# A change to a kernel

A Trainium2 kernel in Tile for eight cores. Each change is traced through the code before it is run; then its result is given, and at the end why.

## The inputs

From the reference program:

~~~python
kernel_name = 'mk_recurrent_d1_jaxref_r8_3e0b0f'
~~~

The reference program's inputs, by name, type and shape, before any split over the cores:

~~~text
L0_attn_x: bfloat16 [8, 512, 128]
L0_attn_Wq: bfloat16 [128, 128]
L0_attn_Wk: bfloat16 [128, 128]
L0_attn_Wv: bfloat16 [128, 128]
L0_attn_Wo: bfloat16 [128, 128]
L0_attn_compressibility: bfloat16 [16, 1, 1]
L0_attn_phase_threshold: bfloat16 [16, 1, 1]
L0_ffn_norm1_w: bfloat16 [128]
L0_ffn_norm2_w: bfloat16 [128]
L0_ffn_wq: bfloat16 [128, 128]
L0_ffn_wk: bfloat16 [128, 128]
L0_ffn_wv: bfloat16 [128, 128]
L0_ffn_wo: bfloat16 [128, 128]
L0_ffn_router_w: bfloat16 [128, 8]
L0_ffn_sh_gate: bfloat16 [128, 256]
L0_ffn_sh_up: bfloat16 [128, 256]
L0_ffn_sh_down: bfloat16 [256, 128]
L0_ffn_e_gate: bfloat16 [8, 128, 256]
L0_ffn_e_up: bfloat16 [8, 128, 256]
L0_ffn_e_down: bfloat16 [8, 256, 128]
~~~

## The kernel

This version passes the check below.

~~~python
import numpy as np
import ml_dtypes
import concourse.bass as bass
import concourse.tile as tile
from concourse import mybir
F32 = mybir.dt.float32
BF = mybir.dt.bfloat16
F16 = mybir.dt.float16
AF = mybir.ActivationFunctionType
OP = mybir.AluOpType
AX = mybir.AxisListType
RSQ8 = 8.0**-0.5
SHIFT = -141.0
LIM_MAX = 127000.0
LIM_MEAN = 1100.0
def input_shard_spec():
    return {"L0_attn_x": (("core_a", "core_b", "hbm"), None, None)}
def _consts():
    p = np.arange(128)
    ident = np.eye(128, dtype=np.float32)
    causal = (p[:, None] <= p[None, :]).astype(np.float32)
    oneB = np.stack([(p % 4 == 3) & (p % 32 < 8), SHIFT * (p % 32 == 3)], axis=1).astype(np.float32)
    maskA = (((p[:, None] % 32) // 16 == np.arange(2)[None, :]) & (p[:, None] % 16 < 8)).astype(np.float32)
    oneA = (((p[:, None] % 32) // 16 == np.arange(2)[None, :]) & (p[:, None] % 16 == 8)).astype(np.float32)
    iota = np.tile(np.arange(8, dtype=np.float32)[None, :], (128, 1))
    selA = np.zeros((16, 2, 128), np.float32)
    for g in range(2):
        for pp in range(128):
            selA[4 * (pp // 32) + 2 * g + (pp % 32) // 16, g, pp] = 1.0
    rowA = np.stack([p % 16 < 8, p % 16 == 8] * 2, axis=1)
    f32 = np.concatenate([oneB, maskA, oneA, iota, rowA, ident], axis=1).astype(np.float32)
    selE = np.zeros((8, 8, 128), np.float32)
    for e in range(8):
        selE[e, e, :] = 1.0
    hsel = (4 * (p // 32) + p % 4)[:, None] == np.arange(16)[None, :]
    bf = np.concatenate([ident, causal, causal, hsel], axis=1)
    b16 = ml_dtypes.bfloat16
    return f32, selA.reshape(16, 256), bf.astype(b16), selE.reshape(8, 1024).astype(b16)
def kernel(tc, ins, outs):
    nc = tc.nc
    out = outs[0]
    cf_np, sA_np, cb_np, sE_np = _consts()
    cf_d = nc.inline_tensor(cf_np, name="consts_f")
    sA_d = nc.inline_tensor(sA_np, name="consts_sa")
    cb_d = nc.inline_tensor(cb_np, name="consts_b")
    sE_d = nc.inline_tensor(sE_np, name="consts_se")
    I = {k[3:]: v[tuple(slice(None) for _ in v.shape)] for k, v in ins.items()}
    with (
        tc.sbuf_pool(name="cst", bufs=1) as cst,
        tc.sbuf_pool(name="wrk", bufs=2) as wrk,
        tc.psum_pool(name="pss", bufs=3) as pss,
        tc.psum_pool(name="psa", bufs=1) as psa,
    ):
        def sb(name, shape, dt=F32):
            return cst.tile(list(shape), dt, name=name)
        def ps2(dt=F32):
            return pss.tile([128, 2, 512 if dt == F32 else 1024], dt, tag="s", name="s")
        def bankof(tag, shape=(128, 512), dt=F32):
            return psa.tile(list(shape), dt, tag=tag, name=tag)
        x = sb("x", [128, 4, 128], BF)
        nc.sync.dma_start(out=x[:], in_=I["attn_x"][0].rearrange("(p t) d -> p t d", t=4))
        cb = sb("cb", cb_np.shape, BF)
        nc.scalar.dma_start(out=cb[:], in_=cb_d[:, :])
        wA = sb("wA", [128, 4, 128], BF)
        small = sb("small", [128, 4], BF)
        nc.scalar.dma_start(out=small[0:16, 2:3], in_=I["attn_compressibility"].rearrange("h a b -> h (a b)"))
        nc.sync.dma_start(out=wA[:, 0, :], in_=I["attn_Wq"][:, :])
        nc.scalar.dma_start(out=small[0:16, 3:4], in_=I["attn_phase_threshold"].rearrange("h a b -> h (a b)"))
        nc.sync.dma_start(out=wA[:, 1, :], in_=I["attn_Wk"][:, :])
        nc.scalar.preload_act_table_set("natural_log_exp_and_others")
        selA = sb("selA", [16, 256])
        nc.sync.dma_start(out=selA[:], in_=sA_d[:, :])
        cf = sb("cf", cf_np.shape)
        nc.sync.dma_start(out=cf[:], in_=cf_d[:, :])
        wB = sb("wB", [128, 4, 128], BF)
        nc.gpsimd.dma_start(out=wA[:, 2, :], in_=I["attn_Wv"][:, :])
        nc.gpsimd.dma_start(out=wB[:, 0, :], in_=I["ffn_wq"][:, :])
        nc.sync.dma_start(out=wB[:, 1, :], in_=I["ffn_wk"][:, :])
        nc.sync.dma_start(out=small[:, 0:1], in_=I["ffn_norm1_w"].unsqueeze(1))
        nc.sync.dma_start(out=wB[:, 2, :], in_=I["ffn_wv"][:, :])
        nc.sync.dma_start(out=wA[:, 3, :], in_=I["attn_Wo"][:, :])
        nc.sync.dma_start(out=wB[:, 3, :], in_=I["ffn_wo"][:, :])
        nc.sync.dma_start(out=small[:, 1:2], in_=I["ffn_norm2_w"].unsqueeze(1))
        rw = sb("rw", [128, 8], BF)
        nc.sync.dma_start(out=rw[:], in_=I["ffn_router_w"][:, :])
        selE = sb("selE", [8, 1024], BF)
        nc.sync.dma_start(out=selE[:], in_=sE_d[:, :])
        gw = sb("gw", [128, 9, 256], BF)
        uw = sb("uw", [128, 9, 256], BF)
        dw = sb("dw", [128, 9, 2, 128], BF)
        nc.sync.dma_start(out=gw[:, 8, :], in_=I["ffn_sh_gate"][:, :])
        nc.sync.dma_start(out=uw[:, 8, :], in_=I["ffn_sh_up"][:, :])
        nc.sync.dma_start(out=dw[:, 8], in_=I["ffn_sh_down"].rearrange("(f p) d -> p f d", p=128))
        oneB, qshift, maskA, oneA, iota = cf[:, 0:1], cf[:, 1:2], cf[:, 2:4], cf[:, 4:6], cf[:, 6:14]
        rowA, identf = cf[:, 14:18], cf[:, 18:146]
        identb, causal, hsel = cb[:, 0:128], cb[:, 128:384], cb[:, 384:400]
        mhalf = sb("mhalf", [128, 2])
        nc.gpsimd.memset(mhalf[:], -0.5)
        wqA = sb("wqA", [128, 2, 128], BF)
        wkA = sb("wkA", [128, 2, 128], BF)
        nc.gpsimd.memset(wqA[:].bitcast(F32), 0.0)
        nc.gpsimd.memset(wkA[:].bitcast(F32), 0.0)
        qkB = sb("qkB", [128, 2, 4, 512], BF)
        wqk = sb("wqk", [128, 2, 4, 8, 4], BF)
        vA = sb("vA", [128, 16, 2, 96], BF)
        vB = sb("vB", [128, 16, 2, 96], F16)
        for v in (vA, vB):
            nc.gpsimd.memset(v[:, :, :, 16:48].bitcast(F32), 0.0)
            for mh in range(2):
                nc.gpsimd.memset(v[:, :, mh, :].rearrange("p a (m c) -> p a m c", c=48)[:, :, :, 8:16], 1.0)
        prologue = tc.manual_schedule()
        prologue.__enter__()
        st = sb("st", [128, 4, 6])
        mv = sb("mv", [128, 4, 2])
        for t in range(4):
            nc.vector.bn_stats(st[:, t, :], x[:, t, :])
        for t in range(4):
            nc.vector.bn_aggr(mv[:, t, :], st[:, t, :])
        vv = sb("vv", [128, 2, 4])
        nc.vector.tensor_scalar(vv[:, 0, :], mv[:, :, 1], 1e-5, None, op0=OP.add)
        nc.vector.tensor_scalar(vv[:, 1, :], mv[:, :, 1], 1.0 + 1e-6, 1e-11, op0=OP.mult, op1=OP.add)
        lv, rr, sv = sb("lv", [128, 2, 4]), sb("rr", [128, 2, 4]), sb("sv", [16, 8])
        nc.scalar.activation(lv[:], vv[:], AF.Ln)
        nc.scalar.activation(sv[:, 0:1], small[0:16, 2:3], AF.Abs)
        nc.scalar.activation(rr[:], lv[:], AF.Exp, scale=-0.5)
        nc.scalar.activation(sv[:, 1:2], sv[:, 0:1], AF.Exp, scale=-1.0)
        nc.scalar.activation(sv[:, 2:3], sv[:, 1:2], AF.Ln, bias=1.0)
        rA, rB = rr[:, 0, :], rr[:, 1, :]
        xn = sb("xn", [128, 4, 128], BF)
        hn = sb("hn", [128, 4, 128])
        xn32 = sb("xn32", [128, 4, 128])
        def xn_op(t):
            nc.vector.tensor_scalar(xn[:, t, :], x[:, t, :], mv[:, t, 0:1], rA[:, t : t + 1], op0=OP.subtract, op1=OP.mult)
        xn_op(0)
        xn_op(1)
        nc.vector.tensor_scalar(sv[:, 3:4], small[0:16, 2:3], 0.0, 1e-6, op0=OP.max, op1=OP.add)
        nc.vector.tensor_tensor(sv[:, 4:5], sv[:, 2:3], sv[:, 3:4], op=OP.add)
        xn_op(2)
        nc.vector.reciprocal(sv[:, 5:6], sv[:, 4:5])
        xn_op(3)
        nc.vector.tensor_scalar(sv[:, 6:7], sv[:, 5:6], RSQ8, None, op0=OP.mult)
        nc.vector.scalar_tensor_tensor(sv[:, 7:8], small[0:16, 3:4], -1.0, sv[:, 5:6], op0=OP.mult, op1=OP.mult)
        for t in range(4):
            nc.vector.tensor_scalar(hn[:, t, :], x[:, t, :], mv[:, t, 0:1], rB[:, t : t + 1], op0=OP.subtract, op1=OP.mult)
        ptw = ps2(BF)
        for n in range(2):
            nc.tensor.transpose(ptw[:, 0, 128 * n : 128 * n + 128], wA[:, n, :], identb)
        for n, dst in enumerate((wqA, wkA)):
            src = ptw[:, 0, 128 * n : 128 * n + 128].rearrange("p (i g c) -> p g i c", i=4, g=2)
            for g in range(2):
                d = dst[:, g, :].rearrange("p (c s) -> p c s", s=16)[:, :, 0:8]
                nc.scalar.activation(d, src[:, g].rearrange("p i (b d) -> p i b d", b=2), AF.Copy)
        pxt = ps2(BF)
        for t in range(4):
            nc.tensor.transpose(pxt[:, 0, 128 * t : 128 * t + 128], xn[:, t, :], identb)
        xT = sb("xT", [128, 512], BF)
        nc.scalar.activation(xT[:].rearrange("c (p t) -> c t p", t=4), pxt[:, 0, 0:512].rearrange("c (t p) -> c t p", t=4), AF.Copy)
        psc = ps2()
        for g in range(2):
            nc.tensor.matmul(psc[:, 0, 2 * g : 2 * g + 2], lhsT=selA[:, 128 * g : 128 * g + 128], rhs=sv[:, 6:8], start=True, stop=True)
        sbA = sb("sbA", [128, 4])
        nc.vector.tensor_tensor(sbA[:], psc[:, 0, 0:4], rowA, op=OP.mult)
        nc.scalar.preload_act_table_set("sigmoid_and_others")
        nrm = sb("nrm", [128, 2])
        nc.gpsimd.tensor_copy(nrm[:, 0:1], small[:, 0:1])
        for n in range(2):
            nc.gpsimd.tensor_copy(wqk[:, n], wB[:, n, :].rearrange("p (i m d) -> p i d m", i=4, m=4))
        nc.gpsimd.tensor_copy(qkB[:, 0].rearrange("p m q -> p (m q)"), qshift.broadcast_to([128, 2048]))
        nc.gpsimd.tensor_copy(qkB[:, 1].rearrange("p m q -> p (m q)"), oneB.broadcast_to([128, 2048]))
        prologue.__exit__(None, None, None)
        qA = sb("qA", [128, 2, 512], BF)
        kA = sb("kA", [128, 4, 512], BF)
        def projA_k(g, b, pk):
            nc.vector.tensor_scalar(kA[:, 2 * g + b, :], pk[:], maskA[:, b : b + 1], oneA[:, b : b + 1], op0=OP.mult, op1=OP.add)
        def projA_k(g, b, pk):
            nc.vector.tensor_scalar(kA[:, 2 * g + b, :], pk, maskA[:, b : b + 1], oneA[:, b : b + 1], op0=OP.mult, op1=OP.add)
        def projA(g):
            pq = bankof("accB")[:]
            pk = ps2()[:, 0, :] if g == 0 else bankof("accA")[:]
            nc.tensor.matmul(pq, lhsT=wqA[:, g, :], rhs=xT[:], start=True, stop=True)
            nc.tensor.matmul(pk, lhsT=wkA[:, g, :], rhs=xT[:], start=True, stop=True)
            nc.vector.tensor_scalar(qA[:, g, :], pq, sbA[:, 2 * g : 2 * g + 1], sbA[:, 2 * g + 1 : 2 * g + 2], op0=OP.mult, op1=OP.add)
            if g == 0:
                nc.scalar.activation(kA[:, 0, :], pk, AF.Identity, bias=oneA[:, 0:1], scale=maskA[:, 0:1])
                return pk
            projA_k(g, 0, pk)
            projA_k(g, 1, pk)
        wvo = sb("wvo", [128, 2, 128], BF)
        hT = sb("hT", [128, 512], BF)
        hL = sb("hL", [128, 512], BF)
        qk2 = sb("qk2", [128, 2, 2, 512], BF)
        def wv_prep(tag):
            ptv = bankof(tag, (128, 1024), BF)
            for n in range(2):
                nc.tensor.transpose(ptv[:, 128 * n : 128 * n + 128], wA[:, 2 + n, :], identb)
            nc.vector.tensor_copy(wvo[:].rearrange("p n c -> p (n c)"), ptv[:, 0:256])
        def h_prep(tag):
            pht = bankof(tag)
            for t in range(4):
                nc.tensor.transpose(pht[:, 128 * t : 128 * t + 128], hn[:, t, :], identf)
            nc.vector.tensor_scalar(hT[:], pht[:], nrm[:, 0:1], None, op0=OP.mult)
            nc.vector.scalar_tensor_tensor(hL[:], pht[:], nrm[:, 0:1], hT[:], op0=OP.mult, op1=OP.subtract)
        def vproj(dst, parts, w, tag):
            pv = bankof(tag)
            for t in range(4):
                for n, lhs in enumerate(parts):
                    nc.tensor.matmul(pv[:, 128 * t : 128 * t + 128], lhsT=lhs[:, 128 * t : 128 * t + 128], rhs=w, start=n == 0, stop=n == len(parts) - 1)
            src = pv[:].rearrange("p (a h m c) -> p a h m c", a=16, h=2, m=2)
            for mh in range(2):
                d = dst[:, :, mh, :].rearrange("p a (m c) -> p a m c", c=48)[:, :, :, 0:8]
                nc.vector.tensor_copy(d, src[:, :, mh])
        def projB(n, tag):
            pq = bankof(tag)
            w = wqk[:, n].rearrange("p i d m -> p (i d m)")
            nc.tensor.matmul(pq[:], lhsT=w, rhs=hT[:], start=True, stop=False)
            nc.tensor.matmul(pq[:], lhsT=w, rhs=hL[:], start=False, stop=True)
            if n == 0:
                nc.vector.tensor_copy(qk2[:, n, 0, :], pq[:])
            else:
                nc.vector.tensor_scalar(qk2[:, n, 0, :], pq[:], 1.0, 0.0, op0=OP.mult, op1=OP.add, accum_out=gd[:, 0:1])
            nc.gpsimd.tensor_tensor(sq[:, n, :], qk2[:, n, 0, :], qk2[:, n, 0, :], op=OP.mult)
            nc.vector.tensor_tensor(qk2[:, n, 1, :], pq[:], qk2[:, n, 0, :], op=OP.subtract)
            scr = tc.dram_tile([2, 128, 512], BF, name=f"scr{n}")
            nc.sync.dma_start(out=scr.rearrange("a p q -> p a q"), in_=qk2[:, n])
            scrs[n] = scr
        scrs = {}
        def spread():
            for n in range(2):
                for r, part in enumerate(((0, 0, 1), (0, 1, 0))[n]):
                    dst = qkB[:].rearrange("(j r) n m q -> j r n (m q)", r=4)[:, r, n]
                    nc.sync.dma_start(out=dst, in_=scrs[n][part].rearrange("(j m) q -> j (m q)", m=4))
        def expert_loads():
            for h in range(2):
                es = slice(4 * h, 4 * h + 4)
                nc.sync.dma_start(out=gw[:, es, :], in_=I["ffn_e_gate"][es].rearrange("e d f -> d e f"))
                nc.sync.dma_start(out=uw[:, es, :], in_=I["ffn_e_up"][es].rearrange("e d f -> d e f"))
                nc.sync.dma_start(
                    out=dw[:, es].rearrange("p e f d -> p (e f) d"),
                    in_=I["ffn_e_down"][es].rearrange("e (f p) d -> p (e f) d", p=128),
                )
        sq = sb("sq", [128, 2, 512], BF)
        gd = sb("gd", [128, 1])
        km = sb("km", [128, 1], BF)
        gh = sb("gh", [16, 8])
        flag = sb("flag", [1, 1], mybir.dt.int32)
        def guard_norms():
            nc.vector.scalar_tensor_tensor(km[:], gd[:], 512.0**-2, gd[:], op0=OP.mult, op1=OP.mult)
            for n, tag in enumerate(("accB", "accA")):
                pn = bankof(tag)
                nc.tensor.matmul(pn[0:16, :], lhsT=hsel, rhs=sq[:, n, :], start=True, stop=True)
                nc.vector.reduce_max(gh[:, n : n + 1], pn[0:16], axis=AX.X)
            pm = bankof("accB")
            nc.tensor.matmul(pm[0:16, 0:1], lhsT=hsel, rhs=km[:], start=True, stop=True)
            nc.vector.scalar_tensor_tensor(gh[:, 2:3], pm[0:16, 0:1], LIM_MAX / LIM_MEAN, gh[:, 1:2], op0=OP.mult, op1=OP.max)
            nc.vector.tensor_tensor(gh[:, 3:4], gh[:, 2:3], gh[:, 0:1], op=OP.mult)
            nc.vector.tensor_scalar(gh[:, 4:5], gh[:, 3:4], LIM_MAX, None, op0=OP.is_gt)
        def guard_flag():
            pf = bankof("accB")
            nc.tensor.matmul(pf[0:1, 0:1], lhsT=gh[:, 4:5], rhs=gh[:, 4:5], start=True, stop=True)
            nc.vector.tensor_copy(flag[:], pf[0:1, 0:1])
        def guard():
            eng = (mybir.EngineType.PE, mybir.EngineType.DVE, mybir.EngineType.SP)
            bad = nc.values_load(flag[0:1, 0:1], engines=eng, min_val=0, max_val=16)
            with tc.If(bad > 0):
                Mx = sb("Mx", [128, 4, 4, 4])
                for m in range(4):
                    for qt in range(4):
                        for p in range(2):
                            ps = ps2()
                            for j in range(2):
                                r = slice(32 * (2 * p + j), 32 * (2 * p + j) + 32)
                                nc.tensor.matmul(ps[:, j, :], lhsT=qkB[r, 0, m, 128 * qt : 128 * qt + 128], rhs=qkB[r, 1, m, :], start=True, stop=True)
                            nc.vector.reduce_max(Mx[:, qt, m, 2 * p : 2 * p + 2], ps[:], axis=AX.X)
                Mb = sb("Mb", [128, 2, 4, 16], BF)
                mv_ = Mx[:].rearrange("p t m i -> p t (m i)")
                nc.vector.tensor_scalar(mv_, mv_, -1.0, SHIFT, op0=OP.mult, op1=OP.add)
                nc.vector.tensor_copy(Mb[:, 0], mv_)
                nc.vector.tensor_tensor(Mb[:, 1], mv_, Mb[:, 0], op=OP.subtract)
                Mt = sb("Mt", [16, 2, 512], BF)
                for n in range(2):
                    pt = ps2(BF)
                    for qt in range(4):
                        nc.tensor.transpose(pt[0:16, 0, 128 * qt : 128 * qt + 128], Mb[:, n, qt, :], identb)
                    nc.vector.tensor_copy(Mt[:, n, :], pt[0:16, 0, 0:512])
                for n in range(2):
                    for m in range(4):
                        nc.sync.dma_start(out=qkB[:].rearrange("(i s) n m q -> i s n m q", s=32)[:, 3 + 4 * n, 0, m, :], in_=Mt[4 * m : 4 * m + 4, n, :])
        acc = {}
        def bank(key, tag):
            if key not in acc:
                acc[key] = bankof(tag)
            return acc[key]
        def vsl(v, kt, i, m):
            return v[:, kt * 4 + i, m // 2, 32 * (m % 2) : 32 * (m % 2) + 32]
        def s_B(hf, m, kp, p):
            ps = ps2()
            for k in range(2):
                kt = 2 * kp + k
                for j in range(2):
                    i = 2 * p + j
                    r = slice(32 * i, 32 * i + 32)
                    nc.tensor.matmul(ps[:, j, 256 * k : 256 * k + 256], lhsT=qkB[r, 1, m, 128 * kt : 128 * kt + 128], rhs=qkB[r, 0, m, 256 * hf : 256 * hf + 256], start=True, stop=True)
            return ps
        def act_B(hf, m, kp, p, ps):
            P = wrk.tile([128, 2, 2, 256], BF, tag="PB", name="PB", bufs=5)
            nc.scalar.activation(P[:].rearrange("p a b c -> p (a b c)"), ps[:].rearrange("p a b -> p (a b)"), AF.Exp, scale=RSQ8)
            return P
        def av_B(hf, m, kp, Ps):
            X = bank(("B", hf), "accB")
            for k in range(2):
                kt = 2 * kp + k
                first, last = (m % 2 == 0 and kt == 0), (m % 2 == 1 and kt == 3)
                for i in range(4):
                    nc.tensor.matmul(X[32 * i : 32 * i + 32, 256 * (m // 2) : 256 * (m // 2) + 256], lhsT=vsl(vB, kt, i, m), rhs=Ps[i // 2][:, i % 2, k, :], start=first, stop=last, skip_group_check=True)
        A_N = (512, 512, 256)
        A_D = (128, 256, 128)
        A_P = (((0, 0, 0, 512),), ((3, 0, 384, 128), (1, 128, 128, 384)), ((2, 0, 256, 256),))
        def s_A(m, p, kind):
            ps = ps2()
            for kt, c, q0, nq in A_P[kind]:
                for j in range(2):
                    i = 2 * p + j
                    r = slice(32 * i, 32 * i + 32)
                    nc.tensor.matmul(ps[:, j, c : c + nq], lhsT=kA[r, m, 128 * kt : 128 * kt + 128], rhs=qA[r, m // 2, q0 : q0 + nq], start=True, stop=True)
            return ps
        def act_A(m, p, kind, ps):
            n = A_N[kind]
            T = wrk.tile([128, 2, 256 if n == 256 else 512], F32, tag=f"T{n}", name="T", bufs=5 if n == 256 else 10)
            nc.scalar.activation(T[:, :, 0:n], ps[:, :, 0:n], AF.Sigmoid, scale=2.0)
            return T
        pool_n = (4, 5, 10, 11)
        def dve_A(m, p, kind, T, pool):
            n, nd = A_N[kind], A_D[kind]
            P = wrk.tile([128, 2, 512], BF, tag="PA", name="PA", bufs=12)
            if pool:
                U = wrk.tile([128, 2, 256], F32, tag="U", name="U", bufs=1)
                nc.gpsimd.tensor_tensor(U[:], T[:], T[:], op=OP.mult)
                nc.gpsimd.tensor_tensor(P[:, :, 0:n], U[:], T[:], op=OP.subtract)
            else:
                nc.vector.scalar_tensor_tensor(P[:, :, 0:n], T[:, :, 0:n], -1.0, T[:, :, 0:n], op0=OP.add, op1=OP.mult)
            mk = causal[:, 0:nd].unsqueeze(1).broadcast_to([128, 2, nd])
            nc.gpsimd.tensor_tensor(P[:, :, 0:nd], P[:, :, 0:nd], mk, op=OP.mult)
            return P
        def av_A(m, p, kind, P):
            X = bank(("A", m // 2), "accA")
            for kt, c, q0, nq in A_P[kind]:
                first = m % 2 == 0 and kt == 0
                last = m % 2 == 1 and kt == 2
                for j in range(2):
                    i = 2 * p + j
                    nc.tensor.matmul(X[32 * i : 32 * i + 32, q0 : q0 + nq], lhsT=vsl(vA, kt, i, m), rhs=P[:, j, c : c + nq], start=first, stop=last, skip_group_check=True)
        ZA = sb("ZA", [128, 16, 32], F16)
        sA = sb("sA", [128, 512])
        def finish_A(mh):
            X = bank(("A", mh), "accA")
            TX = wrk.tile([128, 16, 2, 16], F32, tag="TX", name="TX", bufs=2)
            nc.vector.transpose(TX[:].rearrange("p a b c -> p (a b c)"), X[:])
            rd = wrk.tile([128, 16, 2], F32, tag="rd", name="rd", bufs=2)
            nc.vector.tensor_scalar(rd[:], TX[:, :, :, 8], -2.5e-7, None, op0=OP.add)
            nc.vector.reciprocal(rd[:], rd[:])
            zz = ZA[:].rearrange("p a (h m d) -> p a h m d", h=2, m=2)[:, :, mh]
            nc.vector.tensor_tensor(zz, TX[:, :, :, 0:8], rd[:].unsqueeze(3).broadcast_to([128, 16, 2, 8]), op=OP.mult)
        ctxA = sb("ctxA", [128, 512], F16)
        def ctx_A():
            nc.vector.transpose(ctxA[:], ZA[:].rearrange("p a b -> p (a b)"))
        def post_A():
            cv = ctxA[:].rearrange("c (p t) -> c t p", t=4)
            pa = ps2()
            for t in range(4):
                nc.tensor.matmul(pa[:, 0, 128 * t : 128 * t + 128], lhsT=cv[:, t, :], rhs=wvo[:, 1, :], start=True, stop=True)
            nc.scalar.activation(sA[:], pa[:, 0, :], AF.Copy)
        X2 = sb("X2", [128, 512])
        h2b = sb("h2b", [128, 512], BF)
        xe = sb("xe", [128, 8, 256], BF)
        cw = sb("cw", [128, 2, 8])
        def chain(hf):
            def pb(dt=F32):
                if hf == 0:
                    return ps2(dt)[:, 0, :]
                return bankof("accB", (128, 512) if dt == F32 else (128, 1024), dt)[:]
            def w(name, shape, dt=F32):
                return wrk.tile(list(shape), dt, tag=name, name=name, bufs=2)
            hs = slice(256 * hf, 256 * hf + 256)
            cs = [slice(256 * hf + 128 * t, 256 * hf + 128 * t + 128) for t in range(2)]
            ctx, X = w("ctxB", [128, 256], F16), bank(("B", hf), "accB")
            TX = w("TXB", [128, 2, 8, 2, 16])
            nc.vector.transpose(TX[:].rearrange("p h a b c -> p (h a b c)"), X[:])
            rd = w("rdB", [128, 2, 8, 2])
            nc.vector.reciprocal(rd[:], TX[:, :, :, :, 8])
            Z = w("ZB", [128, 8, 32], F16)
            for mh in range(2):
                zz = Z[:].rearrange("p a (h m d) -> p a h m d", h=2, m=2)[:, :, mh]
                nc.vector.tensor_tensor(zz, TX[:, mh, :, :, 0:8], rd[:, mh].unsqueeze(3).broadcast_to([128, 8, 2, 8]), op=OP.mult)
            nc.vector.transpose(ctx[:], Z[:].rearrange("p a b -> p (a b)"))
            yield
            px = pb()
            for t in range(2):
                nc.tensor.matmul(px[:, 128 * t : 128 * t + 128], lhsT=ctx[:, 128 * t : 128 * t + 128], rhs=wB[:, 3, :], start=True, stop=True)
            nc.vector.tensor_tensor(X2[:, hs], px[:, 0:256], xn32[:].rearrange("p t d -> p (t d)")[:, hs], op=OP.add)
            ms, junk, r2 = w("ms", [128, 2]), w("junk", [128, 256]), w("r2", [128, 2])
            for t in range(2):
                jt = junk[:, 128 * t : 128 * t + 128]
                if hf == 0:
                    nc.vector.scalar_tensor_tensor(jt, X2[:, cs[t]], 1.0 / 128, X2[:, cs[t]], op0=OP.mult, op1=OP.mult, accum_out=ms[:, t : t + 1])
                else:
                    nc.scalar.activation(jt, X2[:, cs[t]], AF.Square, scale=128.0**-0.5, accum_out=ms[:, t : t + 1])
            nc.vector.tensor_scalar(ms[:], ms[:], 1e-6, None, op0=OP.add)
            nc.gpsimd.tensor_tensor(r2[:], ms[:], mhalf[:], op=OP.pow)
            yield
            h2 = w("h2", [128, 256])
            for t in range(2):
                c = slice(128 * t, 128 * t + 128)
                if hf == 0:
                    nc.vector.tensor_scalar(h2[:, c], X2[:, cs[t]], r2[:, t : t + 1], None, op0=OP.mult)
                else:
                    nc.scalar.activation(h2[:, c], X2[:, cs[t]], AF.Copy, scale=r2[:, t : t + 1])
            yield
            ph2 = pb()
            for t in range(2):
                c = slice(128 * t, 128 * t + 128)
                nc.tensor.transpose(ph2[:, c], h2[:, c], identf)
            h2l = w("h2l", [128, 256], BF)
            if hf == 0:
                nc.vector.tensor_scalar(h2b[:, hs], ph2[:, 0:256], nrm[:, 1:2], None, op0=OP.mult)
            else:
                nc.scalar.activation(h2b[:, hs], ph2[:, 0:256], AF.Copy, scale=nrm[:, 1:2])
            nc.vector.scalar_tensor_tensor(h2l[:], ph2[:, 0:256], nrm[:, 1:2], h2b[:, hs], op0=OP.mult, op1=OP.subtract)
            yield
            pl = pb()[:, 0:16].rearrange("p (t e) -> p t e", t=2)
            for t in range(2):
                nc.tensor.matmul(pl[:, t, :], lhsT=h2b[:, cs[t]], rhs=rw[:], start=True, stop=False)
                nc.tensor.matmul(pl[:, t, :], lhsT=h2l[:, 128 * t : 128 * t + 128], rhs=rw[:], start=False, stop=True)
            lg, mx, ix = w("lg", [128, 2, 8]), w("mx", [128, 2, 8]), w("ix", [128, 2, 8], mybir.dt.uint32)
            nc.vector.tensor_copy(lg[:], pl)
            for t in range(2):
                nc.vector.max(mx[:, t, :], lg[:, t, :])
            ee, th = w("ee", [128, 2, 8]), w("th", [128, 2, 8])
            nc.vector.tensor_tensor(ee[:], mx[:], mx[:, :, 0:1].broadcast_to([128, 2, 8]), op=OP.subtract)
            yield
            nc.scalar.activation(th[:], ee[:], AF.Tanh, scale=0.5)
            for t in range(2):
                nc.vector.max_index(ix[:, t, :], mx[:, t, :], lg[:, t, :])
            ixf = w("ixf", [128, 2, 2])
            nc.vector.tensor_copy(ixf[:], ix[:, :, 0:2])
            oh = w("oh", [128, 2, 2, 8])
            io = iota.unsqueeze(1).broadcast_to([128, 2, 8])
            for k in range(2):
                nc.vector.tensor_tensor(oh[:, k], io, ixf[:, :, k : k + 1].broadcast_to([128, 2, 8]), op=OP.is_equal)
            yield
            om, sm, dd, u = w("om", [128, 2, 8]), w("sm", [128, 2]), w("dd", [128, 2]), w("u", [128, 2])
            nc.vector.tensor_scalar(om[:], th[:], -1.0, 1.0, op0=OP.mult, op1=OP.add)
            nc.vector.reciprocal(om[:], om[:])
            nc.vector.scalar_tensor_tensor(om[:], th[:], 1.0, om[:], op0=OP.add, op1=OP.mult)
            nc.vector.reduce_sum(sm[:], om[:], axis=AX.X)
            nc.vector.reciprocal(sm[:], sm[:])
            nc.vector.scalar_tensor_tensor(dd[:], om[:, :, 1], -1.0, sm[:], op0=OP.add, op1=OP.mult)
            yield
            nc.scalar.activation(u[:], dd[:], AF.Tanh, scale=-0.5)
            yield
            w12 = w("w12", [128, 2, 2])
            nc.vector.tensor_scalar(w12[:, :, 0], u[:], 0.5, 0.5, op0=OP.mult, op1=OP.add)
            nc.vector.tensor_scalar(w12[:, :, 1], u[:], -0.5, 0.5, op0=OP.mult, op1=OP.add)
            for k in range(2):
                nc.vector.tensor_tensor(oh[:, k], oh[:, k], w12[:, :, k : k + 1].broadcast_to([128, 2, 8]), op=OP.mult)
            if hf == 1:
                nc.vector.tensor_tensor(cw[:], oh[:, 0], oh[:, 1], op=OP.add)
                return
            cmb = w("cmb", [128, 2, 8], BF)
            nc.vector.tensor_tensor(cmb[:], oh[:, 0], oh[:, 1], op=OP.add)
            yield
            pct, cT = pb(BF), w("cT", [8, 256], BF)
            for t in range(2):
                nc.tensor.transpose(pct[0:8, 128 * t : 128 * t + 128], cmb[:, t, :], identb)
            nc.vector.tensor_copy(cT[:], pct[0:8, 0:256])
            for g in range(2):
                yield
                pc = ps2()
                for k in range(4):
                    e = 4 * g + k
                    nc.tensor.matmul(pc[:, k // 2, 256 * (k % 2) : 256 * (k % 2) + 256], lhsT=selE[:, 128 * e : 128 * e + 128], rhs=cT[:], start=True, stop=True)
                pcv = pc[:].rearrange("p a (b n) -> p (a b) n", b=2)
                nc.vector.tensor_tensor(xe[:, 4 * g : 4 * g + 4, :], pcv, h2b[:, hs].unsqueeze(1).broadcast_to([128, 4, 256]), op=OP.mult)
        every = [sb(f"every{h}", [128, 8, 256], BF) for h in range(2)]
        mine = [sb(f"mine{h}", [128, 256], BF) for h in range(2)]
        eorder = [8] + list(range(8))
        xf = x[:].rearrange("p t d -> p (t d)")
        ov = out.rearrange("r (p t) d -> p r t d", t=4)
        units = []
        units += [("A", m, p, kind) for m in range(4) for kind in range(3) for p in range(2)]
        for g in range(2):
            units += [("B", g, m, kp, p) for m in range(4) for kp in range(2) for p in range(2)]
        with tc.manual_schedule():
            pk0 = projA(0)
            h_prep("accA")
            projA_k(0, 1, pk0)
            todo = {}
            def at(step, f, *a):
                todo.setdefault(step, []).append((f, a))
            def pool_misc():
                nc.gpsimd.tensor_copy(nrm[:, 1:2], small[:, 1:2])
                for t in range(4):
                    nc.gpsimd.tensor_scalar(xn32[:, t, :], x[:, t, :], mv[:, t, 0:1], rA[:, t : t + 1], op0=OP.subtract, op1=OP.mult)
            ch = [chain(0), chain(1)]
            def step_chain(hf):
                next(ch[hf], None)
            def stt(n):
                state["P", n] = dve_A(*units[n][1:], state.pop(("T", n)), n in pool_n)
            def flush_A(n0):
                for n in (n0, n0 + 1):
                    av_A(*units[n][1:], state.pop(("P", n)))
            at(30, pool_misc)
            at(-1, projB, 0, "accB")
            at(1, projB, 1, "accA")
            at(1, spread)
            at(3, projA, 1)
            at(5, vproj, vB, (hT, hL), wB[:, 2, :], "accA")
            at(6, wv_prep, "accB")
            at(8, guard_norms)
            at(9, vproj, vA, (xT,), wvo[:, 0, :], "accA")
            at(11, guard_flag)
            dve_n = [n for n in range(24) if n not in pool_n]
            for n, stp in zip(dve_n, (9, 10, 12, 13, 15, 16, 18, 19, 21, 22, 23, 24, 25, 26, 28, 29, 31, 32, 34, 35)):
                at(stp, stt, n)
            for n in pool_n:
                at(n + 1, stt, n)
            at(13, guard)
            at(13, expert_loads)
            for k, stp in enumerate((14, 17, 17, 21, 24, 24, 27, 29, 30, 33, 36, 38)):
                at(stp, flush_A, 2 * k)
            at(25, finish_A, 0)
            at(39, finish_A, 1)
            for stp in (42, 44, 46, 47, 48, 49, 50, 51, 52, 53, 54, 55):
                at(stp, step_chain, 0)
            at(45, ctx_A)
            state = {}
            def s_of(n):
                if n < len(units) and n not in state:
                    u = units[n]
                    state[n] = (s_A if u[0] == "A" else s_B)(*u[1:])
            s_of(0)
            s_of(1)
            for f, a in todo.pop(-1):
                f(*a)
            for n in range(len(units)):
                s_of(n + 2)
                u = units[n]
                if u[0] == "A":
                    state["T", n] = act_A(*u[1:], state.pop(n))
                else:
                    state["P", n] = act_B(*u[1:], state.pop(n))
                    if u[4]:
                        at(n + 1, av_B, *u[1:4], (state.pop(("P", n - 1)), state.pop(("P", n))))
                for f, a in sorted(todo.pop(n, []), key=lambda z: z[0] is not av_B):
                    f(*a)
            for k in sorted(todo):
                for f, a in todo[k]:
                    f(*a)
            with tc.collective(replica_groups=[list(range(8))], shared_outs=[every[0][:], every[1][:]], sems=2) as cc:
                def down(hf, py, hh, e, first, last):
                    for f in range(2):
                        for tt in range(2):
                            nc.tensor.matmul(py[:, 128 * tt : 128 * tt + 128], lhsT=hh[:, 256 * f + 128 * tt : 256 * f + 128 * tt + 128], rhs=dw[:, e, f, :], start=first and f == 0 and tt == 0, stop=last and f == 1, skip_group_check=True)
                def final(hf, fin):
                    hs = slice(256 * hf, 256 * hf + 256)
                    gg = wrk.tile([128, 256], F32, tag="gg", name="gg")
                    nc.scalar.activation(gg[:], fin[:], AF.Silu)
                    eng = (nc.gpsimd, nc.vector)[hf]
                    eng.tensor_tensor(gg[:], gg[:], sA[:, hs], op=OP.mult)
                    eng.tensor_tensor(mine[hf][:], gg[:], xf[:, hs], op=OP.add)
                    cc.remote_dma_broadcast_einops(every[hf][:], mine[hf][:], remote_sem=cc.sems[hf], repeat="R p f -> S p R f")
                fin = [wrk.tile([128, 256], F32, tag=f"fin{h}", name=f"fin{h}", bufs=1) for h in range(2)]
                def gu(k):
                    hf, n = divmod(k, 9)
                    e = eorder[n]
                    hs = slice(256 * hf, 256 * hf + 256)
                    pr = ps2()
                    pg, pu = pr[:, 0, :], pr[:, 1, :]
                    src = xe[:, e, :] if e < 8 and hf == 0 else h2b[:, hs]
                    for f in range(2):
                        nc.tensor.matmul(pg[:, 256 * f : 256 * f + 256], lhsT=gw[:, e, 128 * f : 128 * f + 128], rhs=h2b[:, hs], start=True, stop=True)
                    for f in range(2):
                        nc.tensor.matmul(pu[:, 256 * f : 256 * f + 256], lhsT=uw[:, e, 128 * f : 128 * f + 128], rhs=src, start=True, stop=True)
                    sg = wrk.tile([128, 512], BF, tag="sg", name="sg", bufs=4)
                    nc.scalar.activation(sg[:], pg, AF.Silu)
                    return pu, sg
                def mul(pu, sg):
                    hh = wrk.tile([128, 512], BF, tag="hh", name="hh", bufs=4)
                    nc.vector.tensor_tensor(hh[:], pu, sg[:], op=OP.mult)
                    return hh
                py0 = bankof("accA")
                def dn(k, hh):
                    hf, n = divmod(k, 9)
                    e = eorder[n]
                    if hf == 0:
                        down(0, py0, hh, e, n == 0, n == 8)
                        if n == 8:
                            nc.vector.tensor_tensor(fin[0][:], py0[:, 0:256], X2[:, 0:256], op=OP.add)
                            final(0, fin[0])
                        return
                    py = bankof("accB" if n % 2 == 0 else "accA")
                    down(1, py, hh, e, True, True)
                    if n == 0:
                        nc.vector.tensor_tensor(fin[1][:], py[:, 0:256], X2[:, 256:512], op=OP.add)
                    elif n in (1, 3, 5, 7):
                        ys = wrk.tile([128, 256], F32, tag="ys", name="ys", bufs=3)
                        for t in range(2):
                            nc.scalar.activation(ys[:, 128 * t : 128 * t + 128], py[:, 128 * t : 128 * t + 128], AF.Copy, scale=cw[:, t, e : e + 1])
                        if n == 1:
                            nc.gpsimd.tensor_copy(fin1b[:], ys[:])
                        else:
                            nc.gpsimd.tensor_tensor(fin1b[:], fin1b[:], ys[:], op=OP.add)
                    else:
                        for t in range(2):
                            c = slice(128 * t, 128 * t + 128)
                            nc.vector.scalar_tensor_tensor(fin[1][:, c], py[:, c], cw[:, t, e : e + 1], fin[1][:, c], op0=OP.mult, op1=OP.add)
                        if n == 8:
                            nc.vector.tensor_tensor(fin[1][:], fin[1][:], fin1b[:], op=OP.add)
                            final(1, fin[1])
                fin1b = wrk.tile([128, 256], F32, tag="fin1b", name="fin1b", bufs=1)
                step_chain(1)
                chain_at = {1: 1, 2: 1, 4: 1, 5: 1, 6: 1, 7: 1, 8: 1, 9: 1}
                live, hhs = {}, {}
                for k in range(18 + 2):
                    if k < 18:
                        live[k] = gu(k)
                    if 0 <= k - 2 < 18:
                        dn(k - 2, hhs.pop(k - 2))
                    for _ in range(chain_at.get(k, 0)):
                        step_chain(1)
                    if k == 4:
                        post_A()
                    if k < 18:
                        hhs[k] = mul(*live.pop(k))
                for hf in range(2):
                    cc.wait_inc(cc.sems[hf], 16, acquire=[every[hf][:]])
                    for q in range(2):
                        (nc.sync, nc.scalar)[q].dma_start(out=ov[:, 4 * q : 4 * q + 4, 2 * hf : 2 * hf + 2, :], in_=every[hf][:, 4 * q : 4 * q + 4, :].rearrange("p r (t d) -> p r t d", t=2))
~~~

## The check

Each version is built for the chip and then run in the instruction-level simulator with its race detector on. The run must end, and the outputs must be finite and agree with the reference within bounds. A version can fail by a data race, a semaphore race, a deadlock, NaN or inf, wrong values, a read of memory that it has not written, or a refusal by the build. The simulator fills memory that was never written with NaN and refuses most reads of bytes that still belong to an earlier tile. Tile gives a tile its slot at its first write; tiles of one tag take their slots in the order in which the code first writes them, while other ready work may be reordered; a deadlock over slots is found when the kernel is built.

## Change 1, to the kernel above

~~~diff
--- before.py
+++ after.py
@@ -18,7 +18,7 @@
 def _consts():
     p = np.arange(128)
     ident = np.eye(128, dtype=np.float32)
-    causal = (p[:, None] <= p[None, :]).astype(np.float32)
+    causal = np.where(p[:, None] <= p[None, :], 0.0, -1e30).astype(np.float32)
     oneB = np.stack([(p % 4 == 3) & (p % 32 < 8), SHIFT * (p % 32 == 3)], axis=1).astype(np.float32)
     maskA = (((p[:, None] % 32) // 16 == np.arange(2)[None, :]) & (p[:, None] % 16 < 8)).astype(np.float32)
     oneA = (((p[:, None] % 32) // 16 == np.arange(2)[None, :]) & (p[:, None] % 16 == 8)).astype(np.float32)
@@ -94,6 +94,8 @@
         oneB, qshift, maskA, oneA, iota = cf[:, 0:1], cf[:, 1:2], cf[:, 2:4], cf[:, 4:6], cf[:, 6:14]
         rowA, identf = cf[:, 14:18], cf[:, 18:146]
         identb, causal, hsel = cb[:, 0:128], cb[:, 128:384], cb[:, 384:400]
+        zero = sb("zero", [128, 512], BF)
+        nc.gpsimd.memset(zero[:].bitcast(F32), 0.0)
         mhalf = sb("mhalf", [128, 2])
         nc.gpsimd.memset(mhalf[:], -0.5)
         wqA = sb("wqA", [128, 2, 128], BF)
@@ -142,6 +144,11 @@
         nc.vector.scalar_tensor_tensor(sv[:, 7:8], small[0:16, 3:4], -1.0, sv[:, 5:6], op0=OP.mult, op1=OP.mult)
         for t in range(4):
             nc.vector.tensor_scalar(hn[:, t, :], x[:, t, :], mv[:, t, 0:1], rB[:, t : t + 1], op0=OP.subtract, op1=OP.mult)
+        idle = bankof("accB")
+        def warm(n):
+            for _ in range(n):
+                nc.tensor.matmul(idle[:], lhsT=zero[:, 0:128], rhs=zero[:], start=True, stop=True)
+        warm(3)
         ptw = ps2(BF)
         for n in range(2):
             nc.tensor.transpose(ptw[:, 0, 128 * n : 128 * n + 128], wA[:, n, :], identb)
@@ -152,12 +159,14 @@
                 nc.scalar.activation(d, src[:, g].rearrange("p i (b d) -> p i b d", b=2), AF.Copy)
         pxt = ps2(BF)
         for t in range(4):
+            warm((2, 0, 1, 0)[t])
             nc.tensor.transpose(pxt[:, 0, 128 * t : 128 * t + 128], xn[:, t, :], identb)
         xT = sb("xT", [128, 512], BF)
         nc.scalar.activation(xT[:].rearrange("c (p t) -> c t p", t=4), pxt[:, 0, 0:512].rearrange("c (t p) -> c t p", t=4), AF.Copy)
         psc = ps2()
         for g in range(2):
             nc.tensor.matmul(psc[:, 0, 2 * g : 2 * g + 2], lhsT=selA[:, 128 * g : 128 * g + 128], rhs=sv[:, 6:8], start=True, stop=True)
+        warm(2)
         sbA = sb("sbA", [128, 4])
         nc.vector.tensor_tensor(sbA[:], psc[:, 0, 0:4], rowA, op=OP.mult)
         nc.scalar.preload_act_table_set("sigmoid_and_others")
@@ -249,6 +258,7 @@
                 pn = bankof(tag)
                 nc.tensor.matmul(pn[0:16, :], lhsT=hsel, rhs=sq[:, n, :], start=True, stop=True)
                 nc.vector.reduce_max(gh[:, n : n + 1], pn[0:16], axis=AX.X)
+        def guard_sums():
             pm = bankof("accB")
             nc.tensor.matmul(pm[0:16, 0:1], lhsT=hsel, rhs=km[:], start=True, stop=True)
             nc.vector.scalar_tensor_tensor(gh[:, 2:3], pm[0:16, 0:1], LIM_MAX / LIM_MEAN, gh[:, 1:2], op0=OP.mult, op1=OP.max)
@@ -321,25 +331,26 @@
                 for j in range(2):
                     i = 2 * p + j
                     r = slice(32 * i, 32 * i + 32)
-                    nc.tensor.matmul(ps[:, j, c : c + nq], lhsT=kA[r, m, 128 * kt : 128 * kt + 128], rhs=qA[r, m // 2, q0 : q0 + nq], start=True, stop=True)
+                    nc.tensor.matmul(ps[:, j, c : c + nq], lhsT=kA[r, m, 128 * kt : 128 * kt + 128], rhs=qA[r, m // 2, q0 : q0 + nq], start=c == 0, stop=False, skip_group_check=True)
+            nd = A_D[kind]
+            for j in range(2):
+                nc.tensor.matmul(ps[:, j, 0:nd], lhsT=identb, rhs=causal[:, 0:nd], start=False, stop=True, skip_group_check=True)
             return ps
         def act_A(m, p, kind, ps):
             n = A_N[kind]
-            T = wrk.tile([128, 2, 256 if n == 256 else 512], F32, tag=f"T{n}", name="T", bufs=5 if n == 256 else 10)
+            T = wrk.tile([128, 2, 256 if n == 256 else 512], F32, tag=f"T{n}", name="T", bufs=4 if n == 256 else 11)
             nc.scalar.activation(T[:, :, 0:n], ps[:, :, 0:n], AF.Sigmoid, scale=2.0)
             return T
-        pool_n = (4, 5, 10, 11)
+        pool_n = (4, 5, 10, 11, 16, 17, 22, 23)
         def dve_A(m, p, kind, T, pool):
-            n, nd = A_N[kind], A_D[kind]
-            P = wrk.tile([128, 2, 512], BF, tag="PA", name="PA", bufs=12)
+            n = A_N[kind]
+            P = wrk.tile([128, 2, 512], BF, tag="PA", name="PA", bufs=11)
             if pool:
                 U = wrk.tile([128, 2, 256], F32, tag="U", name="U", bufs=1)
                 nc.gpsimd.tensor_tensor(U[:], T[:], T[:], op=OP.mult)
                 nc.gpsimd.tensor_tensor(P[:, :, 0:n], U[:], T[:], op=OP.subtract)
             else:
                 nc.vector.scalar_tensor_tensor(P[:, :, 0:n], T[:, :, 0:n], -1.0, T[:, :, 0:n], op0=OP.add, op1=OP.mult)
-            mk = causal[:, 0:nd].unsqueeze(1).broadcast_to([128, 2, nd])
-            nc.gpsimd.tensor_tensor(P[:, :, 0:nd], P[:, :, 0:nd], mk, op=OP.mult)
             return P
         def av_A(m, p, kind, P):
             X = bank(("A", m // 2), "accA")
@@ -513,25 +524,26 @@
             at(1, projB, 1, "accA")
             at(1, spread)
             at(3, projA, 1)
-            at(5, vproj, vB, (hT, hL), wB[:, 2, :], "accA")
-            at(6, wv_prep, "accB")
+            at(6, vproj, vB, (hT, hL), wB[:, 2, :], "accB")
+            at(7, wv_prep, "accA")
             at(8, guard_norms)
-            at(9, vproj, vA, (xT,), wvo[:, 0, :], "accA")
-            at(11, guard_flag)
+            at(10, guard_sums)
+            at(11, vproj, vA, (xT,), wvo[:, 0, :], "accA")
+            at(12, guard_flag)
             dve_n = [n for n in range(24) if n not in pool_n]
-            for n, stp in zip(dve_n, (9, 10, 12, 13, 15, 16, 18, 19, 21, 22, 23, 24, 25, 26, 28, 29, 31, 32, 34, 35)):
+            for n, stp in zip(dve_n, (13, 14, 15, 16, 18, 19, 20, 22, 23, 24, 25, 26, 28, 29, 31, 32)):
                 at(stp, stt, n)
             for n in pool_n:
                 at(n + 1, stt, n)
             at(13, guard)
             at(13, expert_loads)
-            for k, stp in enumerate((14, 17, 17, 21, 24, 24, 27, 29, 30, 33, 36, 38)):
+            for k, stp in enumerate((17, 19, 19, 22, 25, 25, 27, 29, 29, 32, 35, 35)):
                 at(stp, flush_A, 2 * k)
-            at(25, finish_A, 0)
-            at(39, finish_A, 1)
+            at(26, finish_A, 0)
+            at(36, finish_A, 1)
             for stp in (42, 44, 46, 47, 48, 49, 50, 51, 52, 53, 54, 55):
                 at(stp, step_chain, 0)
-            at(45, ctx_A)
+            at(38, ctx_A)
             state = {}
             def s_of(n):
                 if n < len(units) and n not in state:
~~~

### Trace

1. The hunks, in order.
- `_consts`: `causal` becomes 0 / -1e30, additive, still stored twice in `cb`.
- `zero` [128,512] BF, memset on GpSimd.
- `idle` on tag accB, and `warm` matmuls at four places in the prologue.
- `guard_sums` is split out of `guard_norms`.
- `s_A`: `start=c == 0`, `stop=False`, plus identity matmuls over columns 0:nd of both banks of `ps`.
- T512 goes 10→11, T256 5→4, PA 12→11. `pool_n` takes all kind 2 units. The GpSimd mask multiply goes.
- Steps and acc tags are rescheduled.

2. Mask values. The mask matmul has `lhsT=identb`, so out[p,q] = causal[p,q], with p the key and q the query. Every non-identity product is a zero times a finite number (-1e30 is finite in bf16), so no NaN arises. A masked score becomes about -1e30, and Sigmoid with scale 2 gives 0. Then (T-1)*T = 0 on VectorE, and T*T-T = 0 on GpSimd. That equals the old multiply by 0; unmasked scores gain 0.

3. Mask columns.
- Kind 0: kt 0 at c 0, q from 0, nd 128: diagonal block.
- Kind 1: kt 3 at c 0 with q 384..511, then kt 1 at c 128 with q from 128. nd 256 covers both diagonals with the doubled `causal`.
- Kind 2: kt 2 at c 0, q from 256, nd 128.

All diagonals are covered and nothing else is.

4. Do the accumulate bits behave? In kind 1 the c=0 matmul starts and clears the bits of its whole bank over all four quadrants, then sets columns 0:128. The c=128 matmul has start False and finds clear bits, so it overwrites 128:512. The mask matmul finds set bits in 0:256 and adds. The Trainium skill's PSUM page gives exactly this rule: clear over the 2 KiB bank and written quadrants, then add or overwrite by bit. Bank j holds only row i=2p+j, so the two starts do not touch each other. `stop` has no hardware effect, and the groups carry `skip_group_check=True`.

5. Do different row tiles write one bank at once? The score matmul uses rows 32i..32i+31; the mask matmul uses all 128 rows. The full matmul includes the score matmul's own rows, so these are not disjoint row tiles; the PSUM page says matmuls start and complete in program order and names different row tiles of one tiling mode as the hazard. The two score tiles of a pair stay in banks 0 and 1. No collision follows from the lines.

6. `warm`: `zero` is written by GpSimd over all 128 × 1024 bytes (256 F32 words) before its PE reads. `idle` is one accB tile, [128,512] F32, one bank, and is never read. The next accB tile is pq in `projA(0)`, written by PE too. Interleaving with the transposes touches other banks. This closes.

7. T slots. T512 tiles are written at steps 0-3, 6-9, 12-15, 18-21 and freed by `stt` at 13,14,15,16,18,19,20,22,...
- After step 12: nine live.
- Step 13 adds one before `stt(0)` frees one: ten.
- Steps 14 and 15: ten again.
- Step 21: nine.

The peak is ten of eleven. T256 for 4,5 / 10,11 / 16,17 / 22,23 is freed one step later on GpSimd, so at most two of four are live. U is [128,2,256], and all eight pool units have n=256, so shapes match.

8. PA slots, in write order 4,5,10,11,0,1,2,3,16,6,17,7,8,9,12,22,13,23,14,15,18..21.
- Step 16: eight live.
- Step 17: `stt(16)` nine, flush of 0,1 leaves seven.
- Step 19: ten, flush of 2..5 leaves six.
- Step 22: eight, then six.
- Step 24: ten.
- Step 25: `stt(14)` makes eleven, flush of 8..11 leaves seven.
- Step 29: eight, then four.

The peak is exactly eleven of eleven. Releases are out of write order: at step 22 unit 9 is the fourteenth tile while the third, unit 10, lives until 25. A strict ring of eleven would cycle there, since 9 is flushed before 10 on PE. Slots come from a free pool, though, and those of 2..5 are free by then. This closes on the free pool.

9. Does each flush find its P? (0,1)@17 after 13,14; (2,3)@19 after 15,16; (6,7)@22 after 18,19; (8,9)@25 after 20,22; (14,15)@29 after 25,26; (18,19)@32 after 28,29; (20,21)@35 after 31,32; (22,23)@35 after 23,24. At equal steps `stt` was registered first and the sort is stable. No key is missing.

10. Acc tags. After `projA(1)` at 3: vB on accB at 6, `wv_prep` on accA at 7, norms on both at 8, sums on accB at 10, vA on accA at 11, flag on accB at 12. Each tile is drained by VectorE before the next of its tag. `wvo` is written at 7 and read at 11; `km` and gh[:,0:2] are written at 8 and read at 10; `flag` at 12 precedes `guard` at 13. Accumulator A0 runs from 17 to the flush at 25, `finish_A(0)` is 26, and A1 opens at 27 and closes at 35 before 36. `ctx_A` at 38 follows both halves of ZA.

11. Space. The change is +4096 -2048 -2048 +1024 = +1024 B. Constants, with `zero` left out, come to about 87,818 B; PB to rd add 92,416; the chain tags about 13,776; gg, fin, sg, hh, ys and fin1b 16,384. That is 210,394, plus `zero` is 211,418, and roughly 500 B of 32-byte padding makes about 211,950. The skill's SBUF page gives about 208 KiB usable, 212,992. It fits by about 1 KiB, narrowly.

12. Weighing: the values and bits hold, and no schedule cycle appears with free-pool slots. The riskiest new access is the mask matmul adding into the bank of a 32-row score matmul; it closes by program order on PE and by the start at c=0. PA at exactly eleven and the narrow space total remain the residual risks. The forecast is a pass.

Verdict before the run: it passes the check (chance of passing: 71 in 100).

### Result

The version passed the check.

## Why change 1 passed

A near version deadlocked:

~~~text
concourse.bass_interp.DeadlockException: Deadlock detected!
Tile T_653 (needed by I-654, InstActivation from kernel.py::333) is waiting for a slot of tag 'T512' of pool 'wrk' (bufs=11); all of that tag's slots are held by T_287, T_296, T_317, T_324, T_358, T_382, T_393, T_407, T_446, T_462, T_644.
Tile s_478 (needed by I-476, BassTileConditionalBlock from kernel.py::265) is waiting for a slot of tag 's' (without tag= or offset=, a tile's tag is its name) of pool 'pss' (bufs=3); only 1 of that tag's slots is held (by s_455), but this control-flow block can't start until as many are free as its body uses.
[cut]
~~~

From that version to this one (the hunks that bear on the fault; 5 others are left out):

~~~diff
--- before.py
+++ after.py
@@ -522,6 +531,4 @@
             at(11, vproj, vA, (xT,), wvo[:, 0, :], "accA")
             at(12, guard_flag)
-            at(13, guard)
-            at(13, expert_loads)
             dve_n = [n for n in range(24) if n not in pool_n]
             for n, stp in zip(dve_n, (13, 14, 15, 16, 18, 19, 20, 22, 23, 24, 25, 26, 28, 29, 31, 32)):
@@ -529,4 +536,6 @@
             for n in pool_n:
                 at(n + 1, stt, n)
+            at(13, guard)
+            at(13, expert_loads)
             for k, stp in enumerate((17, 19, 19, 22, 25, 25, 27, 29, 29, 32, 35, 35)):
                 at(stp, flush_A, 2 * k)
~~~

The tight place is step 13. The entry order is `s_of(15)`, activation of unit 13, then the jobs for 13. `guard` opens a conditional block on PE, DVE and SP whose body uses `ps2()`. By the message it cannot start while one of the three `s` slots is held.

The held score tile is unit 15's: it is the last one the code writes before the block, and unit 14's activation still finds the eleventh T512 slot and lets its score tile go. Unit 15's activation needs a T512 slot too. By then T512 holds units 0-3, 6-9, 12 and 13, ten tiles. Units 14 and 15 make twelve, against `bufs=11`.

In the near version `at(13, guard)` was registered before `at(stp, stt, n)`. The `sorted` key separates only `av_B`, and the sort is stable, so `guard` preceded `stt(0)` on VectorE. The block waited for `s_455`, whose activation waited for a T512 slot, and the `stt(0)` that frees one stood behind the block. That matches the message: eleven T512 slots held, one `s` slot held.

Here `at(13, guard)` follows the `stt` registrations, so `stt(0)` frees unit 0's tile first. Units 1-3, 6-9 and 12-15 then take exactly eleven, and the block can start.

The rule that a block needs its slots free beforehand comes from the message; the order comes from the code. The five hunks left out are not printed, and the near version stopped at this deadlock, so its values were never seen.

The trace in hindsight. The forecast was right. Step 7 decided the T512 question on a false count: "The peak is ten of eleven" is eleven, because `guard` holds VectorE until unit 15's activation, so units 1-3, 6-9 and 12-15 are live before `stt(1)`. The same step's "Steps 14 and 15: ten again" is ten, then eleven. No step tested `guard` against the `s` and T512 slots.

Recounted, the PA peak of eleven in step 8 and the space total of 211,418 B in step 11 both hold. The pass settles the doubts over PA at eleven and over space, as far as the build goes; the mixed row tiles of step 5 are not settled for the chip.

To carry over. When a change delays the jobs that free a pool's slots to the step of a conditional block, count the tiles that must be written before the block can start, and check that the freeing job is registered ahead of the block on its engine.
